# Reworked last column block, split of transpose moves between engines in the first block, finer interleaving of ScalarE copies, and a normalisation tail run per quad instead of per pair

A Trainium2 kernel in raw Bass, reviewed for correctness before it was run.

## The reference

~~~python
import numpy as np
import jax
import jax.numpy as jnp
def _softmax(x, axis=-1):
    return jax.nn.softmax(x, axis=axis)
def _gelu(x):
    return jax.nn.gelu(x, approximate=True)
def _silu(x):
    return jax.nn.silu(x)
def _sigmoid(x):
    return jax.nn.sigmoid(x)
def _layernorm(x, axis=-1, eps=1e-05):
    m = jnp.mean(x, axis=axis, keepdims=True)
    v = jnp.var(x, axis=axis, keepdims=True)
    return (x - m) / jnp.sqrt(v + eps)
def _scatter_add(tgt, idx, src, axis=0):
    return tgt.at[idx].add(src)
def _segment_sum(src, seg, n):
    return jax.ops.segment_sum(src, seg, n)
kernel_name = 'mk_adj_resnorm_d1_adj_r2_208f80'
def setup_inputs(seed: int=0):
    np.random.seed(seed)
    _w = jnp.asarray
    def _rec_inputs():
        import jax
        import jax.numpy as jnp
        _gk = jax.random.key(seed)
        x = 0.0001732 + 1 * jax.random.normal(jax.random.fold_in(_gk, 1), (5120, 64), jnp.float32)
        _a = jax.random.bernoulli(jax.random.fold_in(_gk, 2), 0.00078125, (5120, 5120))
        _af = _a.astype(jnp.float32)
        _af = _af * jax.random.uniform(jax.random.fold_in(_gk, 3), (5120, 5120), jnp.float32, 0.05, 0.02)
        adj = _af
        return (x, adj)
    x, adj = _rec_inputs()
    def _L0_gnn_setup():
        import jax, jax.numpy as jnp
        import numpy as np
        N_USERS = 2048
        N_ITEMS = 3072
        EMB = 64
        LN_EPS = 1e-05
        key = jax.random.key(seed)
        ks = jax.random.split(key, 10)
        N = N_USERS + N_ITEMS
        ego = jax.random.normal(ks[0], (N, EMB), jnp.float32)
        adj = (jax.random.uniform(ks[1], (N, N), jnp.float32) < 0.01).astype(jnp.float32) * 0.02
        xav = float(np.sqrt(6.0 / (EMB + EMB)))
        W_u = jax.random.uniform(ks[2], (EMB, EMB), jnp.float32, -xav, xav)
        W_i = jax.random.uniform(ks[3], (EMB, EMB), jnp.float32, -xav, xav)
        diag_u = jax.random.uniform(ks[4], (N_USERS,), jnp.float32, 0.99, 1.01)
        diag_i = jax.random.uniform(ks[5], (N_ITEMS,), jnp.float32, 0.99, 1.01)
        par_u = jax.random.uniform(ks[6], (2,), jnp.float32, 0.0, 0.99)
        par_i = jax.random.uniform(ks[7], (2,), jnp.float32, 0.0, 0.99)
        ln_gamma = jnp.ones((EMB,), jnp.float32)
        ln_beta = jnp.zeros((EMB,), jnp.float32)
        return {'ego_embeddings': ego, 'adj': adj, 'W_u': W_u, 'diag_u': diag_u, 'par_u': par_u, 'W_i': W_i, 'diag_i': diag_i, 'par_i': par_i, 'ln_gamma': ln_gamma, 'ln_beta': ln_beta}
    _L0_gnn_all = _L0_gnn_setup()
    _L0_gnn_in = {k: v for k, v in _L0_gnn_all.items() if k in ('W_u', 'diag_u', 'par_u', 'W_i', 'diag_i', 'par_i', 'ln_gamma', 'ln_beta')}
    del _L0_gnn_all
    return {'x': x, 'adj': adj, 'L0_gnn_W_u': _L0_gnn_in['W_u'], 'L0_gnn_diag_u': _L0_gnn_in['diag_u'], 'L0_gnn_par_u': _L0_gnn_in['par_u'], 'L0_gnn_W_i': _L0_gnn_in['W_i'], 'L0_gnn_diag_i': _L0_gnn_in['diag_i'], 'L0_gnn_par_i': _L0_gnn_in['par_i'], 'L0_gnn_ln_gamma': _L0_gnn_in['ln_gamma'], 'L0_gnn_ln_beta': _L0_gnn_in['ln_beta']}
def reference(x, adj, L0_gnn_W_u, L0_gnn_diag_u, L0_gnn_par_u, L0_gnn_W_i, L0_gnn_diag_i, L0_gnn_par_i, L0_gnn_ln_gamma, L0_gnn_ln_beta):
    import jax
    import jax.numpy as jnp
    def _L0_gnn_ref(ego_embeddings, adj, W_u, diag_u, par_u, W_i, diag_i, par_i, ln_gamma, ln_beta):
        import jax, jax.numpy as jnp
        import numpy as np
        N_USERS = 2048
        N_ITEMS = 3072
        EMB = 64
        LN_EPS = 1e-05
        nu = diag_u.shape[0]
        res = ego_embeddings
        ego_u = ego_embeddings[:nu]
        ego_i = ego_embeddings[nu:]
        u = par_u[0] * par_u[1] * (diag_u[:, None] * ego_u @ W_u) + ego_u
        i = par_i[0] * par_i[1] * (diag_i[:, None] * ego_i @ W_i) + ego_i
        e = jnp.concatenate([u, i], axis=0)
        h = adj @ (adj.T @ e)
        mu = jnp.mean(h, axis=-1, keepdims=True)
        var = jnp.var(h, axis=-1, keepdims=True)
        out = (h - mu) * jax.lax.rsqrt(var + LN_EPS) * ln_gamma + ln_beta + res
        return out
    x = _layernorm(x + _L0_gnn_ref(x, adj, L0_gnn_W_u, L0_gnn_diag_u, L0_gnn_par_u, L0_gnn_W_i, L0_gnn_diag_i, L0_gnn_par_i, L0_gnn_ln_gamma, L0_gnn_ln_beta), axis=-1)
    return x
_drawn_inputs = setup_inputs
def setup_inputs(seed=0):
    import zlib
    import numpy as np
    out = dict(_drawn_inputs(seed))
    spreads = {'L0_gnn_ln_gamma': (1.0, 0.2), 'L0_gnn_ln_beta': (0.0, 0.1)}
    factors = {'L0_gnn_diag_u': 8.0, 'L0_gnn_W_i': 6.328, 'L0_gnn_diag_i': 8.0}
    for name, (base, spread) in spreads.items():
        noise = np.random.default_rng([zlib.crc32(name.encode()), seed]).standard_normal(out[name].shape)
        drawn = base * np.exp(spread * noise) if base else spread * noise
        out[name] = jnp.asarray(drawn.astype(out[name].dtype))
    for name, factor in factors.items():
        out[name] = (out[name] * factor).astype(out[name].dtype)
    return out
~~~

## The kernel before

This version passed the check below.

~~~python
from contextlib import ExitStack
import concourse.bass as bass
from concourse import mybir
F32 = mybir.dt.float32
BF16 = mybir.dt.bfloat16
ALU = mybir.AluOpType
ACT = mybir.ActivationFunctionType
AX_X = mybir.AxisListType.X
P = 128
S = 32
R = P // S
V = 4
QUAD = P * V
BLOCK = 512
M = BLOCK // P
EPS = 1e-5
PARTS = [(a, (a + d) % R) for d in range(R) for a in range(R)]
SHARES = ((8, 8, 0), (6, 6, 4))
T_AFTER = (4, 5)
def build(nc, x, adj, W_u, diag_u, par_u, W_i, diag_i, par_i, gamma, beta, out):
    N, D = x.shape
    NU = diag_u.shape[0]
    QUADS = N // QUAD
    PAIRS = QUADS // 2
    LAST = PAIRS - 1
    VQ = 2 * LAST
    BLOCKS = N // BLOCK
    UQ = NU // QUAD
    UP = UQ // 2
    G = 2 * V
    assert N % (2 * QUAD) == 0 and N % BLOCK == 0 and NU % (2 * QUAD) == 0 and 2 * D == P
    x_rows = x.rearrange("(q p v) f -> p q v f", p=P, v=V)
    out_rows = out.rearrange("(q p v) f -> p q v f", p=P, v=V)
    adj_rows = adj.rearrange("(q p v) c -> q p v c", p=P, v=V)
    with ExitStack() as ctx:
        def sb(name, shape, dt=F32):
            return ctx.enter_context(nc.sbuf_tensor(name, shape, dt))
        def sem(name):
            return ctx.enter_context(nc.semaphore(name))
        raw = sb("raw", [P, QUADS, V, BLOCK])
        adjT = sb("adjT", [P, QUADS, R, QUAD])
        squares = sb("squares", [P, 2, R, QUAD])
        x_sb = sb("x_sb", [P, QUADS, V, D])
        e_sb = sb("e_sb", [P, QUADS, V, D])
        tT_sb = sb("tT_sb", [P, BLOCK])
        t_sb = sb("t_sb", [P, M, D])
        ident = sb("ident", [P, P])
        centre = sb("centre", [P, 2, D])
        w2 = sb("w2", [P, 2, P])
        zeros = sb("zeros", [P, 512], BF16)
        scale = sb("scale", [P, QUADS, V])
        par = sb("par", [P, 2, 2])
        par01 = sb("par01", [P, 2])
        gb = sb("gb", [P, 2, D])
        eps = sb("eps", [P, 1])
        stat = sb("stat", [P, PAIRS, 7, G])
        xT = adjT[:, 2 * LAST:QUADS, :, :].rearrange("p q i n -> p (q i) n")[:, 0:PAIRS, :]
        yT = e_sb[:, :, :, :].rearrange("p (b q) v f -> p b (q v f)", q=2)
        hT = raw[:, 0:2, :, :].rearrange("p q v c -> p (q v) c")[:, 0:PAIRS, :]
        h_ps = ctx.enter_context(nc.psum_tensor("h_ps", [P, PAIRS, 512], F32))
        t_ps = ctx.enter_context(nc.psum_tensor("t_ps", [P, BLOCK], F32))
        tr_ps = ctx.enter_context(nc.psum_tensor("tr_ps", [P, 2, 512], F32))
        raw_loaded = [sem(f"raw_loaded{q}") for q in range(QUADS)]
        x_loaded = sem("x_loaded")
        w_loaded = sem("w_loaded")
        scale_loaded = sem("scale_loaded")
        gb_loaded = sem("gb_loaded")
        w2_zeroed = sem("w2_zeroed")
        ident_zeroed = sem("ident_zeroed")
        ident_ready = sem("ident_ready")
        centre_set = sem("centre_set")
        centre_ready = sem("centre_ready")
        constants_ready = sem("constants_ready")
        xT_done = sem("xT_done")
        xT_copied = sem("xT_copied")
        yT_done = sem("yT_done")
        yT_copied = sem("yT_copied")
        y_done = sem("y_done")
        y_scaled = sem("y_scaled")
        par_ready = sem("par_ready")
        scale_ready = sem("scale_ready")
        e_ready = sem("e_ready")
        x2_ready = sem("x2_ready")
        quad_gathered = sem("quad_gathered")
        pair_spread = sem("pair_spread")
        quad_squared = sem("quad_squared")
        vector_moved = sem("vector_moved")
        scalar_moved = sem("scalar_moved")
        rest_moved = [sem(f"rest_moved{k}") for k in range(2)]
        REST = 16 * SHARES[1][2]
        tile_turned = sem("tile_turned")
        tile_stored = sem("tile_stored")
        gather_done = sem("gather_done")
        gather_copied = sem("gather_copied")
        t_turned = sem("t_turned")
        t_ready = sem("t_ready")
        hT_copied = sem("hT_copied")
        h_centred = sem("h_centred")
        squared1 = sem("squared1")
        summed1 = sem("summed1")
        rooted1 = sem("rooted1")
        inverted1 = sem("inverted1")
        scaled1 = sem("scaled1")
        times_gamma = sem("times_gamma")
        affine_done = sem("affine_done")
        summed2 = sem("summed2")
        centred2 = sem("centred2")
        squared2 = sem("squared2")
        varied2 = sem("varied2")
        rooted2 = sem("rooted2")
        inverted2 = sem("inverted2")
        out_ready = sem("out_ready")
        out_stored = sem("out_stored")
        block = ctx.enter_context(nc.Block())
        def wait(eng, s, n):
            if not isinstance(n, int) or n > 0:
                eng.wait_ge(s, n)
        def couple(b, c):
            return 2 * b + c // 2, 2 * (c % 2)
        def first(j):
            return isinstance(j, int) and j == 0
        def later_quads(j):
            return range(T_AFTER[0 if first(j) else 1] + 1, VQ)
        def shares(j):
            v, a, d = SHARES[0 if first(j) else 1]
            return PARTS[:v], PARTS[v:v + a], PARTS[v + a:]
        def part(q, k, i, to):
            return squares[S * i:S * i + S, k, to, :], adjT[S * to:S * to + S, q, i, :]
        @block.sync
        def _(sp):
            def load(j, q):
                if q < VQ:
                    if isinstance(j, int) and j == 1:
                        sp.wait_ge(quad_gathered, q + 1)
                    wait(sp, quad_squared, (j - 1) * VQ + q + 1)
                else:
                    wait(sp, tile_turned, (j - 1) * G + V * (q - VQ + 1))
                sp.dma_start(raw[:, q, :, :], adj_rows[q, :, :, bass.ds(j * BLOCK, BLOCK)])\
                    .then_inc(raw_loaded[q], 16)
            def move(j, q):
                for i, to in shares(j)[2]:
                    src, dst = part(q, q % 2, i, to)
                    sp.dma_start(dst, src).then_inc(rest_moved[q % 2], 16)
            sp.dma_start(x_sb[:, :, :, :], x_rows).then_inc(x_loaded, 16)
            sp.wait_ge(w2_zeroed, 1)
            for k, w in enumerate((W_u, W_i)):
                for a in range(2):
                    sp.dma_start(w2[D * a:D * a + D, k, D * a:D * a + D], w).then_inc(w_loaded, 16)
            for q in range(QUADS):
                load(0, q)
            def whole_block(j):
                for q in range(QUADS):
                    load(j + 1, q)
                    if q < VQ and not first(j):
                        move(j, q)
            whole_block(0)
            with sp.Fori(1, BLOCKS - 1) as j:
                whole_block(j)
            for q in range(VQ):
                sp.wait_ge(quad_squared, (BLOCKS - 1) * VQ + q + 1)
                move(BLOCKS - 1, q)
            for b in range(PAIRS):
                sp.wait_ge(out_ready, b + 1)
                sp.dma_start(out_rows[:, 2 * b:2 * b + 2, :, :], e_sb[:, 2 * b:2 * b + 2, :, :])\
                    .then_inc(out_stored, 16)
            sp.wait_ge(out_stored, 16 * PAIRS)
        @block.gpsimd
        def _(pool):
            nc.gpsimd.memset(ident[:, :], 0.0).then_inc(ident_zeroed, 1)
            nc.gpsimd.memset(w2[:, :, :], 0.0).then_inc(w2_zeroed, 1)
            pool.wait_ge(ident_zeroed, 1)
            nc.gpsimd.affine_select(out=ident[:, :], in_=ident[:, :], compare_op=ALU.not_equal, fill=1.0,
                                    base=0, pattern=[[-1, P]], channel_multiplier=1).then_inc(ident_ready, 1)
            for b in range(PAIRS):
                pool.wait_ge(y_scaled, b + 1)
                s = e_sb[:, 2 * b:2 * b + 2, :, :]
                nc.gpsimd.tensor_tensor(s, s, x_sb[:, 2 * b:2 * b + 2, :, :], ALU.add).then_inc(e_ready, 1)
            for k, g in enumerate((gamma, beta)):
                pool.dma_start(gb[:, k, :], g.partition_broadcast(P)).then_inc(gb_loaded, 16)
            pool.wait_ge(e_ready, PAIRS)
            x2 = x_sb[:, :, :, :].rearrange("p q v f -> p (q v) f")
            nc.gpsimd.tensor_tensor(x2, x2, x2, ALU.add).then_inc(x2_ready, 1)
            pool.wait_ge(gb_loaded, 16 * 2)
            pool.wait_ge(x2_ready, 1)
            nc.gpsimd.tensor_tensor(x2, x2, gb[:, 1:2, :].to_broadcast([P, QUADS * V, D]), ALU.add)\
                .then_inc(x2_ready, 1)
            nc.gpsimd.memset(centre[:, :, :], 0.0).then_inc(centre_set, 1)
            pool.wait_ge(centre_set, 1)
            for a in range(2):
                nc.gpsimd.memset(centre[D * a:D * a + D, a, :], -1.0 / D).then_inc(centre_set, 1)
            pool.wait_ge(centre_set, 3)
            cc = centre[:, :, :].rearrange("p a f -> p (a f)")
            nc.gpsimd.tensor_tensor(cc, cc, ident[:, :], ALU.add).then_inc(centre_ready, 1)
            for b in range(PAIRS):
                pool.wait_ge(scaled1, b + 1)
                if b == 0:
                    pool.wait_ge(x2_ready, 2)
                z = e_sb[:, 2 * b:2 * b + 2, :, :].rearrange("p q v f -> p (q v) f")
                nc.gpsimd.tensor_tensor(z, z, gb[:, 0:1, :].to_broadcast([P, G, D]), ALU.mult).then_inc(times_gamma, 1)
                pool.wait_ge(times_gamma, b + 1)
                nc.gpsimd.tensor_tensor(z, z, x2[:, G * b:G * b + G, :], ALU.add).then_inc(affine_done, 1)
        @block.scalar
        def _(act):
            for k, p in enumerate((par_u, par_i)):
                act.dma_start(par[:, k, :], p.partition_broadcast(P)).then_inc(scale_loaded, 16)
            for a, b, d in ((0, UQ, diag_u), (UQ, QUADS, diag_i)):
                act.dma_start(scale[:, a:b, :], d.rearrange("(q p v) -> p q v", p=P, v=V)).then_inc(scale_loaded, 16)
            for b in range(PAIRS):
                act.wait_ge(xT_done, b + 1)
                nc.scalar.copy(xT[:, b, :], h_ps[:, b, :]).then_inc(xT_copied, 1)
            for b in range(PAIRS):
                act.wait_ge(yT_done, b + 1)
                nc.scalar.copy(yT[:, b, :], h_ps[:, b, :]).then_inc(yT_copied, 1)
            def move(j, q):
                act.wait_ge(quad_squared, j * VQ + q + 1)
                last = None
                for i, to in shares(j)[1]:
                    src, dst = part(q, q % 2, i, to)
                    before, last = last, nc.scalar.copy(dst, src)
                last.then_inc(scalar_moved, 1)
                if first(j):
                    before.then_inc(rest_moved[q % 2], REST)
            def store(j, u):
                act.wait_ge(tile_turned, j * G + u + 1)
                nc.scalar.copy(adjT[:, VQ + u // V, :, P * (u % V):P * (u % V) + P],
                               tr_ps[:, u % 2, :].rearrange("p (m r) -> p m r", r=P)).then_inc(tile_stored, 1)
            for q in range(VQ):
                if q not in later_quads(0):
                    move(0, q)
            for u in range(G):
                store(0, u)
            for q in later_quads(0):
                move(0, q)
            for q in range(VQ):
                if q not in later_quads(1):
                    move(1, q)
            with act.Fori(2, BLOCKS) as j:
                for u in range(G):
                    store(j - 1, u)
                for q in later_quads(1):
                    move(j - 1, q)
                for q in range(VQ):
                    if q not in later_quads(1):
                        move(j, q)
            for u in range(G):
                store(BLOCKS - 1, u)
            for q in later_quads(BLOCKS - 1):
                move(BLOCKS - 1, q)
            act.wait_ge(constants_ready, 2)
            def rows(b):
                return e_sb[:, 2 * b:2 * b + 2, :, :].rearrange("p q v f -> p (q v f)")
            def root(b, of, to):
                return nc.scalar.activation(stat[:, b, to, :], stat[:, b, of, :], ACT.Sqrt,
                                            bias=eps[:, :], scale=1.0 / D)
            for n in range(PAIRS + 2):
                if n < PAIRS:
                    act.wait_ge(pair_spread, PAIRS * (BLOCKS - 1) + n + 1)
                    nc.scalar.copy(hT[:, n, :], h_ps[:, n, :]).then_inc(hT_copied, 1)
                    act.wait_ge(h_centred, n + 1)
                    nc.scalar.activation(rows(n), h_ps[:, n, :], ACT.Square).then_inc(squared1, 1)
                    act.wait_ge(summed1, n + 1)
                    root(n, 0, 1).then_inc(rooted1, 1)
                if 0 <= n - 1 < PAIRS:
                    act.wait_ge(centred2, n)
                    nc.scalar.activation(h_ps[:, n - 1, :], rows(n - 1), ACT.Square).then_inc(squared2, 1)
                if 0 <= n - 2:
                    act.wait_ge(varied2, n - 1)
                    root(n - 2, 4, 5).then_inc(rooted2, 1)
        @block.vector
        def _(dve):
            nc.vector.memset(zeros[:, :], 0.0).then_inc(constants_ready, 1)
            nc.vector.memset(eps[:, :], EPS).then_inc(constants_ready, 1)
            def square(j, q):
                k = q % 2
                dve.wait_ge(raw_loaded[q], 16 * (j + 1))
                if k == 0 and not first(j):
                    dve.wait_ge(pair_spread, (j - 1) * PAIRS + q // 2 + 1)
                n = j * VQ + q - 1
                wait(dve, vector_moved, n)
                wait(dve, scalar_moved, n)
                wait(dve, rest_moved[k], REST * (j * (VQ // 2) + q // 2))
                nc.vector.transpose(squares[:, k, :, :].rearrange("p t (a r) -> p a t r", r=S),
                                    raw[:, q, :, :].rearrange("p v (m t c) -> p (v m) t c", t=R, c=S))\
                    .then_inc(quad_squared, 1)
            def move(j, q):
                dve.wait_ge(quad_squared, j * VQ + q + 1)
                for i, to in shares(j)[0]:
                    src, dst = part(q, q % 2, i, to)
                    last = nc.vector.tensor_copy(dst, src)
                last.then_inc(vector_moved, 1)
            def finish_t(j):
                dve.wait_ge(gather_done, j + 1)
                nc.vector.tensor_copy(tT_sb[:, :], t_ps[:, :]).then_inc(gather_copied, 1)
                for half in range(2):
                    dve.wait_ge(t_turned, 2 * j + half + 1)
                    nc.vector.tensor_reduce(
                        t_sb[:, 2 * half:2 * half + 2, :],
                        tr_ps[:, half, 0:2 * P].rearrange("p (m s f) -> p m f s", m=2, s=2),
                        AX_X, ALU.add).then_inc(t_ready, 1)
            EARLY = range(1)
            for q in EARLY:
                square(0, q)
                move(0, q)
            dve.wait_ge(scale_loaded, 16 * 4)
            nc.vector.tensor_tensor(par01[:, :], par[:, :, 0], par[:, :, 1], ALU.mult).then_inc(par_ready, 1)
            dve.wait_ge(par_ready, 1)
            for k, (a, b) in enumerate(((0, UQ), (UQ, QUADS))):
                nc.vector.tensor_scalar(scale[:, a:b, :], scale[:, a:b, :], par01[:, k:k + 1], None,
                                        ALU.mult).then_inc(scale_ready, 1)
            dve.wait_ge(scale_ready, 2)
            for b in range(PAIRS):
                dve.wait_ge(y_done, b + 1)
                s = scale[:, 2 * b:2 * b + 2, :].rearrange("p q v -> p (q v)").unsqueeze(2).to_broadcast([P, G, D])
                nc.vector.tensor_tensor(e_sb[:, 2 * b:2 * b + 2, :, :].rearrange("p q v f -> p (q v) f"),
                                        h_ps[:, b, :].rearrange("p (g f) -> p g f", f=D), s,
                                        ALU.mult).then_inc(y_scaled, 1)
            def whole_block(j):
                for q in range(VQ):
                    if not (first(j) and q in EARLY):
                        square(j, q)
                        move(j, q)
                    if q + 1 == later_quads(j)[0]:
                        finish_t(j)
            whole_block(0)
            with dve.Fori(1, BLOCKS) as j:
                whole_block(j)
            def over_row(b, k):
                return stat[:, b, k, :].unsqueeze(2).to_broadcast([P, G, D])
            def bank(b):
                return h_ps[:, b, :].rearrange("p (g f) -> p g f", f=D)
            def rows(b):
                return e_sb[:, 2 * b:2 * b + 2, :, :].rearrange("p q v f -> p (q v) f")
            def first_norm(b):
                dve.wait_ge(squared1, b + 1)
                nc.vector.tensor_reduce(stat[:, b, 0, :], rows(b), AX_X, ALU.add).then_inc(summed1, 1)
                dve.wait_ge(rooted1, b + 1)
                nc.vector.reciprocal(stat[:, b, 2, :], stat[:, b, 1, :]).then_inc(inverted1, 1)
                dve.wait_ge(inverted1, b + 1)
                nc.vector.tensor_tensor(rows(b), bank(b), over_row(b, 2), ALU.mult).then_inc(scaled1, 1)
            def second_mean(b):
                dve.wait_ge(affine_done, b + 1)
                nc.vector.tensor_reduce(stat[:, b, 3, :], rows(b), AX_X, ALU.add).then_inc(summed2, 1)
                dve.wait_ge(summed2, b + 1)
                nc.vector.scalar_tensor_tensor(rows(b), over_row(b, 3), -1.0 / D, rows(b), ALU.mult, ALU.add)\
                    .then_inc(centred2, 1)
            def second_norm(b):
                dve.wait_ge(squared2, b + 1)
                nc.vector.tensor_reduce(stat[:, b, 4, :], bank(b), AX_X, ALU.add).then_inc(varied2, 1)
                dve.wait_ge(rooted2, b + 1)
                nc.vector.reciprocal(stat[:, b, 6, :], stat[:, b, 5, :]).then_inc(inverted2, 1)
                dve.wait_ge(inverted2, b + 1)
                nc.vector.tensor_tensor(rows(b), rows(b), over_row(b, 6), ALU.mult).then_inc(out_ready, 1)
            for n in range(PAIRS + 2):
                if n < PAIRS:
                    first_norm(n)
                if 0 <= n - 1 < PAIRS:
                    second_mean(n - 1)
                if 0 <= n - 2:
                    second_norm(n - 2)
        @block.tensor
        def _(pe):
            pe.wait_ge(ident_ready, 1)
            pe.wait_ge(x_loaded, 16)
            for b in range(PAIRS):
                for c in range(4):
                    q, v = couple(b, c)
                    last = nc.tensor.transpose(h_ps[:, b, P * c:P * c + P],
                                               x_sb[:, q, v:v + 2, :].rearrange("p v f -> p (v f)"), ident[:, :])
                last.then_inc(xT_done, 1)
            pe.wait_ge(w_loaded, 16 * 4)
            for b in range(PAIRS):
                pe.wait_ge(xT_copied, b + 1)
                nc.tensor.matmul(h_ps[:, b, :], w2[:, 0 if b < UP else 1, :], xT[:, b, :],
                                 start=True, stop=True).then_inc(yT_done, 1)
            for b in range(PAIRS):
                pe.wait_ge(yT_copied, b + 1)
                for c in range(4):
                    last = nc.tensor.transpose(h_ps[:, b, P * c:P * c + P], yT[:, b, P * c:P * c + P], ident[:, :])
                last.then_inc(y_done, 1)
            def gather(j, b, c):
                q, v = couple(b, c)
                if c % 2 == 0:
                    pe.wait_ge(raw_loaded[q], 16 * (j + 1))
                for k in range(2):
                    last = nc.tensor.matmul(t_ps[D * k:D * k + D, :], e_sb[:, q, v + k, :], raw[:, q, v + k, :],
                                            start=(b == 0 and c == 0), stop=(b == LAST and c == 3))
                if b == LAST and c == 3:
                    last.then_inc(gather_done, 1)
                elif c % 2 == 1 and b < LAST and isinstance(j, int):
                    last.then_inc(quad_gathered, 1)
            def turn_tile(j, u):
                if u >= 2:
                    pe.wait_ge(tile_stored, j * G + u - 1)
                for m in range(M):
                    last = nc.tensor.transpose(tr_ps[:, u % 2, P * m:P * m + P],
                                               raw[:, VQ + u // V, u % V, P * m:P * m + P], ident[:, :])
                last.then_inc(tile_turned, 1)
            def turn_t(j, half):
                if half == 0:
                    pe.wait_ge(gather_copied, j + 1)
                pe.wait_ge(tile_stored, j * G + half + 1)
                for m in range(2):
                    last = nc.tensor.transpose(tr_ps[:, half, P * m:P * m + P],
                                               tT_sb[:, P * (2 * half + m):P * (2 * half + m + 1)], ident[:, :])
                last.then_inc(t_turned, 1)
            def spread(j, b, m):
                if m == 0 and b < LAST:
                    pe.wait_ge(vector_moved, j * VQ + 2 * b + 2)
                    pe.wait_ge(scalar_moved, j * VQ + 2 * b + 2)
                    for k in range(2):
                        pe.wait_ge(rest_moved[k], REST * (j * (VQ // 2) + b + 1))
                if m == 0 and b == LAST:
                    pe.wait_ge(tile_stored, (j + 1) * G)
                for k in range(2):
                    if b < LAST:
                        cols = adjT[:, 2 * b + k, :, :].rearrange("p i (v m r) -> p m v i r", v=V, m=M)[:, m, :, :, :]
                    else:
                        cols = adjT[:, 2 * b + k, m, :]
                    last = nc.tensor.matmul(h_ps[D * k:D * k + D, b, :], t_sb[:, m, :], cols,
                                            start=False, stop=(m == M - 1), skip_group_check=True)
                if m == M - 1:
                    last.then_inc(pair_spread, 1)
            def turn_over(j, more):
                def gather_more(c):
                    if more:
                        gather(j + 1, 0, c)
                turn_tile(j, 0)
                turn_tile(j, 1)
                turn_t(j, 0)
                turn_t(j, 1)
                gather_more(0)
                for half in range(2):
                    pe.wait_ge(t_ready, 2 * j + half + 1)
                    turn_tile(j, 2 + half)
                gather_more(1)
                turn_tile(j, 4)
                spread(j, 0, 0)
                turn_tile(j, 5)
                gather_more(2)
                spread(j, 0, 1)
                turn_tile(j, 6)
                gather_more(3)
                spread(j, 0, 2)
                turn_tile(j, 7)
                spread(j, 0, 3)
            for b in range(PAIRS):
                pe.wait_ge(e_ready, b + 1)
                for c in range(4):
                    gather(0, b, c)
            pe.wait_ge(constants_ready, 2)
            for b in range(PAIRS):
                nc.tensor.matmul(h_ps[:, b, :], zeros[:, 0:P], zeros[:, :], start=True, stop=True)
            with pe.Fori(1, BLOCKS) as j:
                turn_over(j - 1, True)
                for b in range(1, PAIRS):
                    for c in range(4):
                        gather(j, b, c)
                        spread(j - 1, b, c)
            def centre_h(b):
                if b == 0:
                    pe.wait_ge(centre_ready, 1)
                pe.wait_ge(hT_copied, b + 1)
                rows = h_ps[:, b, :].rearrange("p (s v f) -> p v s f", s=2, v=V)
                for v in range(V):
                    last = nc.tensor.matmul(rows[:, v, :, :], hT[:, b, P * v:P * v + P], centre[:, :, :],
                                            start=True, stop=True)
                last.then_inc(h_centred, 1)
            turn_over(BLOCKS - 1, False)
            for b in range(1, PAIRS):
                for m in range(M):
                    spread(BLOCKS - 1, b, m)
                centre_h(b - 1)
            centre_h(LAST)
_NAMES = ["x", "adj", "L0_gnn_W_u", "L0_gnn_diag_u", "L0_gnn_par_u", "L0_gnn_W_i", "L0_gnn_diag_i",
          "L0_gnn_par_i", "L0_gnn_ln_gamma", "L0_gnn_ln_beta"]
def kernel(**inputs):
    import numpy as np
    import concourse.bacc as bacc
    from concourse.bass_utils import run_bass_kernel_spmd
    nc = bacc.Bacc("TRN2", target_bir_lowering=False, num_devices=1)
    arrays, args = {}, []
    for name in _NAMES:
        a = np.ascontiguousarray(inputs[name])
        arrays[f"in_{name}"] = a
        args.append(nc.dram_tensor(f"in_{name}", a.shape, mybir.dt.from_np(a.dtype), kind="ExternalInput").ap())
    out = nc.dram_tensor("out_0", inputs["x"].shape, F32, kind="ExternalOutput").ap()
    build(nc, *args, out)
    r = run_bass_kernel_spmd(nc, [arrays], core_ids=[0])
    return r.results[0]["out_0"]
~~~

## The change

The last column block now sends all ten quads through the VectorE 32x32 transpose and the three-way moves, so TensorE no longer turns the last two quads there and goes straight to the final spread. Tiles turned by TensorE are stored in the same layout as the moved quads, so one `cols` view serves every pair. In the first block the sync queue takes its share of moves from quad 5 on, and ScalarE interleaves its copies with the tile stores so that TensorE waits less. The two layer norms at the end run on ten quads instead of five pairs, with the second squares in spare `raw` space, to shorten the pipelined tail.

~~~diff
--- before.py
+++ after.py
@@ -15,8 +15,9 @@
 M = BLOCK // P
 EPS = 1e-5
 PARTS = [(a, (a + d) % R) for d in range(R) for a in range(R)]
 SHARES = ((8, 8, 0), (6, 6, 4))
+LOADED = 5
 T_AFTER = (4, 5)
 def build(nc, x, adj, W_u, diag_u, par_u, W_i, diag_i, par_i, gamma, beta, out):
     N, D = x.shape
     NU = diag_u.shape[0]
@@ -52,11 +53,12 @@
         par = sb("par", [P, 2, 2])
         par01 = sb("par01", [P, 2])
         gb = sb("gb", [P, 2, D])
         eps = sb("eps", [P, 1])
-        stat = sb("stat", [P, PAIRS, 7, G])
+        stat = sb("stat", [P, QUADS, 7, V])
         xT = adjT[:, 2 * LAST:QUADS, :, :].rearrange("p q i n -> p (q i) n")[:, 0:PAIRS, :]
         yT = e_sb[:, :, :, :].rearrange("p (b q) v f -> p b (q v f)", q=2)
+        squares2 = raw[:, 2:4, :, :].rearrange("p q v (a n) -> p (q v a) n", a=2)[:, 0:QUADS, :]
         hT = raw[:, 0:2, :, :].rearrange("p q v c -> p (q v) c")[:, 0:PAIRS, :]
         h_ps = ctx.enter_context(nc.psum_tensor("h_ps", [P, PAIRS, 512], F32))
         t_ps = ctx.enter_context(nc.psum_tensor("t_ps", [P, BLOCK], F32))
         tr_ps = ctx.enter_context(nc.psum_tensor("tr_ps", [P, 2, 512], F32))
@@ -118,12 +120,18 @@
         def couple(b, c):
             return 2 * b + c // 2, 2 * (c % 2)
         def first(j):
             return isinstance(j, int) and j == 0
+        def last_block(j):
+            return isinstance(j, int) and j == BLOCKS - 1
+        def early_quads(j):
+            return range(T_AFTER[0 if first(j) else 1] + 1)
         def later_quads(j):
-            return range(T_AFTER[0 if first(j) else 1] + 1, VQ)
-        def shares(j):
-            v, a, d = SHARES[0 if first(j) else 1]
+            return range(T_AFTER[0 if first(j) else 1] + 1, QUADS if last_block(j) else VQ)
+        def early_shares(j, q):
+            return first(j) and q < LOADED
+        def shares(j, q):
+            v, a, d = SHARES[0 if early_shares(j, q) else 1]
             return PARTS[:v], PARTS[v:v + a], PARTS[v + a:]
         def part(q, k, i, to):
             return squares[S * i:S * i + S, k, to, :], adjT[S * to:S * to + S, q, i, :]
         @block.sync
@@ -137,9 +145,9 @@
                     wait(sp, tile_turned, (j - 1) * G + V * (q - VQ + 1))
                 sp.dma_start(raw[:, q, :, :], adj_rows[q, :, :, bass.ds(j * BLOCK, BLOCK)])\
                     .then_inc(raw_loaded[q], 16)
             def move(j, q):
-                for i, to in shares(j)[2]:
+                for i, to in shares(j, q)[2]:
                     src, dst = part(q, q % 2, i, to)
                     sp.dma_start(dst, src).then_inc(rest_moved[q % 2], 16)
             sp.dma_start(x_sb[:, :, :, :], x_rows).then_inc(x_loaded, 16)
             sp.wait_ge(w2_zeroed, 1)
@@ -150,21 +158,20 @@
                 load(0, q)
             def whole_block(j):
                 for q in range(QUADS):
                     load(j + 1, q)
-                    if q < VQ and not first(j):
+                    if q < VQ:
                         move(j, q)
             whole_block(0)
             with sp.Fori(1, BLOCKS - 1) as j:
                 whole_block(j)
-            for q in range(VQ):
+            for q in range(QUADS):
                 sp.wait_ge(quad_squared, (BLOCKS - 1) * VQ + q + 1)
                 move(BLOCKS - 1, q)
-            for b in range(PAIRS):
-                sp.wait_ge(out_ready, b + 1)
-                sp.dma_start(out_rows[:, 2 * b:2 * b + 2, :, :], e_sb[:, 2 * b:2 * b + 2, :, :])\
-                    .then_inc(out_stored, 16)
-            sp.wait_ge(out_stored, 16 * PAIRS)
+            for q in range(QUADS):
+                sp.wait_ge(out_ready, q + 1)
+                sp.dma_start(out_rows[:, q, :, :], e_sb[:, q, :, :]).then_inc(out_stored, 16)
+            sp.wait_ge(out_stored, 16 * QUADS)
         @block.gpsimd
         def _(pool):
             nc.gpsimd.memset(ident[:, :], 0.0).then_inc(ident_zeroed, 1)
             nc.gpsimd.memset(w2[:, :, :], 0.0).then_inc(w2_zeroed, 1)
@@ -190,16 +197,16 @@
                 nc.gpsimd.memset(centre[D * a:D * a + D, a, :], -1.0 / D).then_inc(centre_set, 1)
             pool.wait_ge(centre_set, 3)
             cc = centre[:, :, :].rearrange("p a f -> p (a f)")
             nc.gpsimd.tensor_tensor(cc, cc, ident[:, :], ALU.add).then_inc(centre_ready, 1)
-            for b in range(PAIRS):
-                pool.wait_ge(scaled1, b + 1)
-                if b == 0:
-                    pool.wait_ge(x2_ready, 2)
-                z = e_sb[:, 2 * b:2 * b + 2, :, :].rearrange("p q v f -> p (q v) f")
-                nc.gpsimd.tensor_tensor(z, z, gb[:, 0:1, :].to_broadcast([P, G, D]), ALU.mult).then_inc(times_gamma, 1)
-                pool.wait_ge(times_gamma, b + 1)
-                nc.gpsimd.tensor_tensor(z, z, x2[:, G * b:G * b + G, :], ALU.add).then_inc(affine_done, 1)
+            pool.wait_ge(x2_ready, 2)
+            for q in range(QUADS):
+                pool.wait_ge(scaled1, q + 1)
+                z = e_sb[:, q, :, :]
+                nc.gpsimd.tensor_tensor(z, z, gb[:, 0:1, :].to_broadcast([P, V, D]), ALU.mult).then_inc(times_gamma, 1)
+                pool.wait_ge(times_gamma, q + 1)
+                nc.gpsimd.tensor_tensor(z, z, x_sb[:, q, :, :], ALU.add).then_inc(affine_done, 1)
+        HELD = 3
         @block.scalar
         def _(act):
             for k, p in enumerate((par_u, par_i)):
                 act.dma_start(par[:, k, :], p.partition_broadcast(P)).then_inc(scale_loaded, 16)
@@ -210,60 +217,67 @@
                 nc.scalar.copy(xT[:, b, :], h_ps[:, b, :]).then_inc(xT_copied, 1)
             for b in range(PAIRS):
                 act.wait_ge(yT_done, b + 1)
                 nc.scalar.copy(yT[:, b, :], h_ps[:, b, :]).then_inc(yT_copied, 1)
-            def move(j, q):
-                act.wait_ge(quad_squared, j * VQ + q + 1)
-                last = None
-                for i, to in shares(j)[1]:
-                    src, dst = part(q, q % 2, i, to)
-                    before, last = last, nc.scalar.copy(dst, src)
-                last.then_inc(scalar_moved, 1)
-                if first(j):
-                    before.then_inc(rest_moved[q % 2], REST)
+            def move(j, q, a=0, b=R * R):
+                mine = shares(j, q)[1]
+                for n in range(a, min(b, len(mine))):
+                    if n == 0:
+                        act.wait_ge(quad_squared, j * VQ + q + 1)
+                    src, dst = part(q, q % 2, *mine[n])
+                    copied = nc.scalar.copy(dst, src)
+                    if n == len(mine) - 2 and early_shares(j, q):
+                        copied.then_inc(rest_moved[q % 2], REST)
+                    if n == len(mine) - 1:
+                        copied.then_inc(scalar_moved, 1)
             def store(j, u):
                 act.wait_ge(tile_turned, j * G + u + 1)
-                nc.scalar.copy(adjT[:, VQ + u // V, :, P * (u % V):P * (u % V) + P],
-                               tr_ps[:, u % 2, :].rearrange("p (m r) -> p m r", r=P)).then_inc(tile_stored, 1)
-            for q in range(VQ):
-                if q not in later_quads(0):
-                    move(0, q)
-            for u in range(G):
-                store(0, u)
-            for q in later_quads(0):
-                move(0, q)
-            for q in range(VQ):
-                if q not in later_quads(1):
-                    move(1, q)
+                nc.scalar.copy(adjT[:, VQ + u // V, :, (u % V) * P:(u % V) * P + P].rearrange("p i (m r) -> p m i r", m=M),
+                               tr_ps[:, u % 2, :].rearrange("p (m i r) -> p m i r", m=M, i=R)).then_inc(tile_stored, 1)
+            def early(j):
+                for q in early_quads(j)[:-1]:
+                    move(j, q)
+                move(j, early_quads(j)[-1], 0, HELD)
+            def over(j):
+                store(j, 0)
+                store(j, 1)
+                move(j, early_quads(j)[-1], HELD)
+                store(j, 2)
+                store(j, 3)
+                for u in range(V, G):
+                    move(j, later_quads(j)[0], 2 * (u - V), 2 * (u - V) + 2)
+                    store(j, u)
+                move(j, later_quads(j)[0], 2 * V)
+                for q in later_quads(j)[1:]:
+                    move(j, q)
+            early(0)
+            over(0)
+            early(1)
             with act.Fori(2, BLOCKS) as j:
-                for u in range(G):
-                    store(j - 1, u)
-                for q in later_quads(1):
-                    move(j - 1, q)
-                for q in range(VQ):
-                    if q not in later_quads(1):
-                        move(j, q)
-            for u in range(G):
-                store(BLOCKS - 1, u)
+                over(j - 1)
+                early(j)
+            move(BLOCKS - 1, early_quads(BLOCKS - 1)[-1], HELD)
             for q in later_quads(BLOCKS - 1):
                 move(BLOCKS - 1, q)
             act.wait_ge(constants_ready, 2)
-            def rows(b):
-                return e_sb[:, 2 * b:2 * b + 2, :, :].rearrange("p q v f -> p (q v f)")
-            def root(b, of, to):
-                return nc.scalar.activation(stat[:, b, to, :], stat[:, b, of, :], ACT.Sqrt,
+            def rows(q):
+                return e_sb[:, q, :, :].rearrange("p v f -> p (v f)")
+            def root(q, of, to):
+                return nc.scalar.activation(stat[:, q, to, :], stat[:, q, of, :], ACT.Sqrt,
                                             bias=eps[:, :], scale=1.0 / D)
-            for n in range(PAIRS + 2):
-                if n < PAIRS:
-                    act.wait_ge(pair_spread, PAIRS * (BLOCKS - 1) + n + 1)
-                    nc.scalar.copy(hT[:, n, :], h_ps[:, n, :]).then_inc(hT_copied, 1)
-                    act.wait_ge(h_centred, n + 1)
-                    nc.scalar.activation(rows(n), h_ps[:, n, :], ACT.Square).then_inc(squared1, 1)
+            for n in range(QUADS + 2):
+                if n < QUADS:
+                    if n % 2 == 0:
+                        act.wait_ge(pair_spread, PAIRS * (BLOCKS - 1) + n // 2 + 1)
+                        nc.scalar.copy(hT[:, n // 2, :], h_ps[:, n // 2, :]).then_inc(hT_copied, 1)
+                        act.wait_ge(h_centred, n // 2 + 1)
+                        nc.scalar.activation(e_sb[:, n:n + 2, :, :].rearrange("p q v f -> p (q v f)"),
+                                             h_ps[:, n // 2, :], ACT.Square).then_inc(squared1, 1)
                     act.wait_ge(summed1, n + 1)
                     root(n, 0, 1).then_inc(rooted1, 1)
-                if 0 <= n - 1 < PAIRS:
+                if 0 <= n - 1 < QUADS:
                     act.wait_ge(centred2, n)
-                    nc.scalar.activation(h_ps[:, n - 1, :], rows(n - 1), ACT.Square).then_inc(squared2, 1)
+                    nc.scalar.activation(squares2[:, n - 1, :], rows(n - 1), ACT.Square).then_inc(squared2, 1)
                 if 0 <= n - 2:
                     act.wait_ge(varied2, n - 1)
                     root(n - 2, 4, 5).then_inc(rooted2, 1)
         @block.vector
@@ -283,9 +297,9 @@
                                     raw[:, q, :, :].rearrange("p v (m t c) -> p (v m) t c", t=R, c=S))\
                     .then_inc(quad_squared, 1)
             def move(j, q):
                 dve.wait_ge(quad_squared, j * VQ + q + 1)
-                for i, to in shares(j)[0]:
+                for i, to in shares(j, q)[0]:
                     src, dst = part(q, q % 2, i, to)
                     last = nc.vector.tensor_copy(dst, src)
                 last.then_inc(vector_moved, 1)
             def finish_t(j):
@@ -296,10 +310,10 @@
                     nc.vector.tensor_reduce(
                         t_sb[:, 2 * half:2 * half + 2, :],
                         tr_ps[:, half, 0:2 * P].rearrange("p (m s f) -> p m f s", m=2, s=2),
                         AX_X, ALU.add).then_inc(t_ready, 1)
-            EARLY = range(1)
-            for q in EARLY:
+            LANDED = range(1)
+            for q in LANDED:
                 square(0, q)
                 move(0, q)
             dve.wait_ge(scale_loaded, 16 * 4)
             nc.vector.tensor_tensor(par01[:, :], par[:, :, 0], par[:, :, 1], ALU.mult).then_inc(par_ready, 1)
@@ -314,47 +328,51 @@
                 nc.vector.tensor_tensor(e_sb[:, 2 * b:2 * b + 2, :, :].rearrange("p q v f -> p (q v) f"),
                                         h_ps[:, b, :].rearrange("p (g f) -> p g f", f=D), s,
                                         ALU.mult).then_inc(y_scaled, 1)
             def whole_block(j):
-                for q in range(VQ):
-                    if not (first(j) and q in EARLY):
+                for q in early_quads(j):
+                    if not (first(j) and q in LANDED):
                         square(j, q)
                         move(j, q)
-                    if q + 1 == later_quads(j)[0]:
-                        finish_t(j)
+                finish_t(j)
+                for q in later_quads(j):
+                    square(j, q)
+                    move(j, q)
             whole_block(0)
-            with dve.Fori(1, BLOCKS) as j:
+            with dve.Fori(1, BLOCKS - 1) as j:
                 whole_block(j)
-            def over_row(b, k):
-                return stat[:, b, k, :].unsqueeze(2).to_broadcast([P, G, D])
-            def bank(b):
-                return h_ps[:, b, :].rearrange("p (g f) -> p g f", f=D)
-            def rows(b):
-                return e_sb[:, 2 * b:2 * b + 2, :, :].rearrange("p q v f -> p (q v) f")
-            def first_norm(b):
-                dve.wait_ge(squared1, b + 1)
-                nc.vector.tensor_reduce(stat[:, b, 0, :], rows(b), AX_X, ALU.add).then_inc(summed1, 1)
-                dve.wait_ge(rooted1, b + 1)
-                nc.vector.reciprocal(stat[:, b, 2, :], stat[:, b, 1, :]).then_inc(inverted1, 1)
-                dve.wait_ge(inverted1, b + 1)
-                nc.vector.tensor_tensor(rows(b), bank(b), over_row(b, 2), ALU.mult).then_inc(scaled1, 1)
-            def second_mean(b):
-                dve.wait_ge(affine_done, b + 1)
-                nc.vector.tensor_reduce(stat[:, b, 3, :], rows(b), AX_X, ALU.add).then_inc(summed2, 1)
-                dve.wait_ge(summed2, b + 1)
-                nc.vector.scalar_tensor_tensor(rows(b), over_row(b, 3), -1.0 / D, rows(b), ALU.mult, ALU.add)\
+            whole_block(BLOCKS - 1)
+            def over_row(q, k):
+                return stat[:, q, k, :].unsqueeze(2).to_broadcast([P, V, D])
+            def bank(q):
+                return h_ps[:, q // 2, 256 * (q % 2):256 * (q % 2) + 256].rearrange("p (v f) -> p v f", f=D)
+            def first_norm(q):
+                rows = e_sb[:, q, :, :]
+                dve.wait_ge(squared1, q // 2 + 1)
+                nc.vector.tensor_reduce(stat[:, q, 0, :], rows, AX_X, ALU.add).then_inc(summed1, 1)
+                dve.wait_ge(rooted1, q + 1)
+                nc.vector.reciprocal(stat[:, q, 2, :], stat[:, q, 1, :]).then_inc(inverted1, 1)
+                dve.wait_ge(inverted1, q + 1)
+                nc.vector.tensor_tensor(rows, bank(q), over_row(q, 2), ALU.mult).then_inc(scaled1, 1)
+            def second_mean(q):
+                rows = e_sb[:, q, :, :]
+                dve.wait_ge(affine_done, q + 1)
+                nc.vector.tensor_reduce(stat[:, q, 3, :], rows, AX_X, ALU.add).then_inc(summed2, 1)
+                dve.wait_ge(summed2, q + 1)
+                nc.vector.scalar_tensor_tensor(rows, over_row(q, 3), -1.0 / D, rows, ALU.mult, ALU.add)\
                     .then_inc(centred2, 1)
-            def second_norm(b):
-                dve.wait_ge(squared2, b + 1)
-                nc.vector.tensor_reduce(stat[:, b, 4, :], bank(b), AX_X, ALU.add).then_inc(varied2, 1)
-                dve.wait_ge(rooted2, b + 1)
-                nc.vector.reciprocal(stat[:, b, 6, :], stat[:, b, 5, :]).then_inc(inverted2, 1)
-                dve.wait_ge(inverted2, b + 1)
-                nc.vector.tensor_tensor(rows(b), rows(b), over_row(b, 6), ALU.mult).then_inc(out_ready, 1)
-            for n in range(PAIRS + 2):
-                if n < PAIRS:
+            def second_norm(q):
+                rows = e_sb[:, q, :, :]
+                dve.wait_ge(squared2, q + 1)
+                nc.vector.tensor_reduce(stat[:, q, 4, :], squares2[:, q, :].rearrange("p (v f) -> p v f", f=D), AX_X, ALU.add).then_inc(varied2, 1)
+                dve.wait_ge(rooted2, q + 1)
+                nc.vector.reciprocal(stat[:, q, 6, :], stat[:, q, 5, :]).then_inc(inverted2, 1)
+                dve.wait_ge(inverted2, q + 1)
+                nc.vector.tensor_tensor(rows, rows, over_row(q, 6), ALU.mult).then_inc(out_ready, 1)
+            for n in range(QUADS + 2):
+                if n < QUADS:
                     first_norm(n)
-                if 0 <= n - 1 < PAIRS:
+                if 0 <= n - 1 < QUADS:
                     second_mean(n - 1)
                 if 0 <= n - 2:
                     second_norm(n - 2)
         @block.tensor
@@ -397,50 +415,45 @@
                 last.then_inc(tile_turned, 1)
             def turn_t(j, half):
                 if half == 0:
                     pe.wait_ge(gather_copied, j + 1)
-                pe.wait_ge(tile_stored, j * G + half + 1)
+                if not last_block(j):
+                    pe.wait_ge(tile_stored, j * G + half + 1)
                 for m in range(2):
                     last = nc.tensor.transpose(tr_ps[:, half, P * m:P * m + P],
                                                tT_sb[:, P * (2 * half + m):P * (2 * half + m + 1)], ident[:, :])
                 last.then_inc(t_turned, 1)
             def spread(j, b, m):
-                if m == 0 and b < LAST:
+                if m == 0 and (b < LAST or last_block(j)):
                     pe.wait_ge(vector_moved, j * VQ + 2 * b + 2)
                     pe.wait_ge(scalar_moved, j * VQ + 2 * b + 2)
                     for k in range(2):
                         pe.wait_ge(rest_moved[k], REST * (j * (VQ // 2) + b + 1))
-                if m == 0 and b == LAST:
+                elif m == 0:
                     pe.wait_ge(tile_stored, (j + 1) * G)
                 for k in range(2):
-                    if b < LAST:
-                        cols = adjT[:, 2 * b + k, :, :].rearrange("p i (v m r) -> p m v i r", v=V, m=M)[:, m, :, :, :]
-                    else:
-                        cols = adjT[:, 2 * b + k, m, :]
+                    cols = adjT[:, 2 * b + k, :, :].rearrange("p i (v m r) -> p m v i r", v=V, m=M)[:, m, :, :, :]
                     last = nc.tensor.matmul(h_ps[D * k:D * k + D, b, :], t_sb[:, m, :], cols,
                                             start=False, stop=(m == M - 1), skip_group_check=True)
                 if m == M - 1:
                     last.then_inc(pair_spread, 1)
-            def turn_over(j, more):
-                def gather_more(c):
-                    if more:
-                        gather(j + 1, 0, c)
+            def turn_over(j):
                 turn_tile(j, 0)
                 turn_tile(j, 1)
                 turn_t(j, 0)
                 turn_t(j, 1)
-                gather_more(0)
+                gather(j + 1, 0, 0)
                 for half in range(2):
                     pe.wait_ge(t_ready, 2 * j + half + 1)
                     turn_tile(j, 2 + half)
-                gather_more(1)
+                gather(j + 1, 0, 1)
                 turn_tile(j, 4)
                 spread(j, 0, 0)
                 turn_tile(j, 5)
-                gather_more(2)
+                gather(j + 1, 0, 2)
                 spread(j, 0, 1)
                 turn_tile(j, 6)
-                gather_more(3)
+                gather(j + 1, 0, 3)
                 spread(j, 0, 2)
                 turn_tile(j, 7)
                 spread(j, 0, 3)
             for b in range(PAIRS):
@@ -450,9 +463,9 @@
             pe.wait_ge(constants_ready, 2)
             for b in range(PAIRS):
                 nc.tensor.matmul(h_ps[:, b, :], zeros[:, 0:P], zeros[:, :], start=True, stop=True)
             with pe.Fori(1, BLOCKS) as j:
-                turn_over(j - 1, True)
+                turn_over(j - 1)
                 for b in range(1, PAIRS):
                     for c in range(4):
                         gather(j, b, c)
                         spread(j - 1, b, c)
@@ -464,13 +477,16 @@
                 for v in range(V):
                     last = nc.tensor.matmul(rows[:, v, :, :], hT[:, b, P * v:P * v + P], centre[:, :, :],
                                             start=True, stop=True)
                 last.then_inc(h_centred, 1)
-            turn_over(BLOCKS - 1, False)
-            for b in range(1, PAIRS):
+            turn_t(BLOCKS - 1, 0)
+            turn_t(BLOCKS - 1, 1)
+            pe.wait_ge(t_ready, 2 * BLOCKS)
+            for b in range(PAIRS):
                 for m in range(M):
                     spread(BLOCKS - 1, b, m)
-                centre_h(b - 1)
+                if b > 0:
+                    centre_h(b - 1)
             centre_h(LAST)
 _NAMES = ["x", "adj", "L0_gnn_W_u", "L0_gnn_diag_u", "L0_gnn_par_u", "L0_gnn_W_i", "L0_gnn_diag_i",
           "L0_gnn_par_i", "L0_gnn_ln_gamma", "L0_gnn_ln_beta"]
 def kernel(**inputs):
~~~

## The check

The check is the build for the chip, then a run in the instruction-level simulator with its race detector on. The run must end, and the outputs must be finite and agree with the reference within bounds. The ways it can end:

A. it passes
B. a data race: two accesses to the same memory (SBUF, PSUM or DRAM) that nothing orders, a PSUM bank conflict among them
C. a semaphore race: a wait that different increments can meet, or an increment or clear that is not ordered with a wait and can change what the wait sees
D. deadlock or hang: instructions wait on each other for ever, whether the build finds the cycle, the simulator stops, or the run times out
E. NaN or inf turns up in an output or on the way
F. wrong values: finite, but they differ from the reference by more than the check allows
G. a read of memory that was never written or still holds another tile's data, or an access out of bounds
H. the build refuses the kernel: no space, an operand or instruction that the hardware rules do not allow, or a check of the builder such as low-precision accumulation
I. the chip stops the program with an error

## The review, before the run

Sizes: QUADS=10, PAIRS=5, LAST=4, VQ=8, BLOCKS=10, G=8, REST=64.

**Last block, quads 8 and 9.** This is the newest path.
- Early quads are 0..5 and later quads are 6..9, so `quad_squared`, `vector_moved` and `scalar_moved` each end at 9*8+10 = 82.
- `spread(9,4,0)` waits for 72+8+2 = 82 on the two move counters. It waits for `rest_moved[k]` >= 64*(36+5) = 64*41, and each parity gets 36+5 groups of 64.
- Overwriting `adjT[8..9]`: `square(9,8)` waits for `pair_spread` >= 8*5+5 = 45, which is the end of `spread(8,4,3)`. ScalarE and sync wait on `quad_squared`, which follows it.
- `raw_loaded[8]` >= 160 matches ten loads.

**Layout.** The moves give `adjT[c,q,i,v*128+m*32+r] = raw[32i+r,q,v,m*128+c]`. The new store views the destination as "p i (m r) -> p m i r" and the source as "p (m i r)". Row 32i+r of tile m therefore lands at the same address. The shared `cols` view is right for pair 4 in every block.

**Wait removed in `turn_t` for the last block.** The earlier readers of `tr_ps` are `store(8,6)` and `store(8,7)`. `spread(8,4,0)`, earlier on TensorE, has already waited for `tile_stored` >= 72. The VectorE reads of block 8 are covered by `t_ready`. `t_sb` is rewritten only after `t_turned`, behind every `spread(8,...)`.

**First-block shares.**
- Quads 0..4 get +64 on `rest_moved` from ScalarE at n = 6 of 8. Quads 5..7 get four DMAs of 16.
- Mixed increments stay ordered. The quad 6 DMAs follow `square(0,6)`, which waits for 192 (quads 0, 2, 4). The quad 7 DMAs follow `square(0,7)`, which waits for quads 1, 3, 5.
- `move(0,q)` on sync sits behind the `quad_squared` wait in `load(1,q)`. `quad_gathered` depends on no move of sync or ScalarE, so sync cannot block there.

**Split ScalarE moves.**
- `HELD` cuts quad 4 in block 0 and quad 5 afterwards. The boundary agrees across `early(1)` and the loop's `over(j - 1)`, and the last block finishes it explicitly.
- Each copy is issued once. For a six-copy share, `scalar_moved` fires in the u=6 step and the remaining ranges are empty.
- `squares[k]` cannot be overwritten meanwhile, because `square(j,q)` waits for `scalar_moved` to include q-2.

**Deadlock.**
- `store(j,4)` now follows two copies of quad 6 (quad 5 in block 0), which need `square` after `finish_t(j)`. That needs `turn_t(j,1)`, hence only `tile_stored` >= 8j+2, met by stores 0 and 1.
- `turn_tile(j,4)` needs 8j+3, met by `store(j,2)` after the copies held back by `HELD`, which wait on nothing new.
- `turn_tile(j,6)` needs `store(j,4)`, whose square needs only quads up to 4 moved. No cycle remains.

**Normalisation tail.**
- `squared1` and `h_centred` count pairs and are waited with q//2+1 or n//2+1. All other statistics count quads.
- ScalarE at step n needs `centred2` >= n and `varied2` >= n-1. VectorE supplies both at step n, `varied2` from `squared2` produced at ScalarE step n-1.
- `squares2` occupies `raw[2..3]` and `hT` occupies `raw[0]` and the start of `raw[1]`, so they are disjoint. The last readers of `raw[2..3]` precede `pair_spread` 46 and `quad_squared` 82, both waited by ScalarE.
- PSUM: VectorE reads bank q//2 after `squared1`. ScalarE has by then left that bank, and TensorE writes only other banks. Moving the second squares to SBUF avoids overwriting the other half of the pair's bank.
- `bank(q)` at column 256*(q%2) matches "p (s v f)" in `centre_h`.
- Pool waits for `x2_ready` 2 and then follows `scaled1` quad by quad.
- Output: ten stores, with a final wait for 160.

**Build.** There is no new allocation, since `stat` has the same size. The new ScalarE destination has three free dimensions, as the VectorE transpose and matmul operands already do. Arithmetic is unchanged.

The least trusted place is the ScalarE order in `over`, together with the last-block counters. Both close with the numbers above.

Chances: A 88%, B 4%, C 1%, D 3%, E 0.5%, F 1.5%, G 0.5%, H 1%, I 0.5%.
Forecast: A

## The result

The version passed the check.

## An earlier try

An earlier version of this change failed with a data race:

~~~text
PsumBankConflict: PSUM bank conflict (core 0): DVE READ(h_ps) and the earlier Activation READ(h_ps) both use PSUM bank 0, partitions 0-31, and nothing orders them: the earlier instruction is Activation instruction #592 and engine DVE is only synchronized with Activation instructions through #591. Two engines may not access one 2048-byte PSUM bank within the same 32-partition quadrant at the same time, reads included and whether or not their bytes overlap (here partitions 0-127 on Activation and 0-127 on DVE): the bank is one single-ported RAM per partition and the hardware does not arbitrate. On trn2 the NEFF runs to completion and NRT reports TRAINIUM_NC_ERROR_TYPE_PSUM_COLLISION (NRT_EXEC_COMPLETED_WITH_ERR, code 1004), a colliding read can return corrupted data and a colliding Activation or DVE write is mostly dropped; measured for every pairing of a PE write, an Activation read or write and a DVE read or write in one block, clean across quadrants and across banks. Order the two with a semaphore wait, or put them on different banks. (neuron-cc's scheduler fences such pairs, in a pass concourse does not run; Tile serializes the accesses to each PSUM bank.)
[cut]
~~~

From that version to this one:

~~~diff
--- before.py
+++ after.py
@@ -57,6 +57,7 @@
         stat = sb("stat", [P, QUADS, 7, V])
         xT = adjT[:, 2 * LAST:QUADS, :, :].rearrange("p q i n -> p (q i) n")[:, 0:PAIRS, :]
         yT = e_sb[:, :, :, :].rearrange("p (b q) v f -> p b (q v f)", q=2)
+        squares2 = raw[:, 2:4, :, :].rearrange("p q v (a n) -> p (q v a) n", a=2)[:, 0:QUADS, :]
         hT = raw[:, 0:2, :, :].rearrange("p q v c -> p (q v) c")[:, 0:PAIRS, :]
         h_ps = ctx.enter_context(nc.psum_tensor("h_ps", [P, PAIRS, 512], F32))
         t_ps = ctx.enter_context(nc.psum_tensor("t_ps", [P, BLOCK], F32))
@@ -260,8 +261,6 @@
             act.wait_ge(constants_ready, 2)
             def rows(q):
                 return e_sb[:, q, :, :].rearrange("p v f -> p (v f)")
-            def bank(q):
-                return h_ps[:, q // 2, 256 * (q % 2):256 * (q % 2) + 256]
             def root(q, of, to):
                 return nc.scalar.activation(stat[:, q, to, :], stat[:, q, of, :], ACT.Sqrt,
                                             bias=eps[:, :], scale=1.0 / D)
@@ -271,12 +270,13 @@
                         act.wait_ge(pair_spread, PAIRS * (BLOCKS - 1) + n // 2 + 1)
                         nc.scalar.copy(hT[:, n // 2, :], h_ps[:, n // 2, :]).then_inc(hT_copied, 1)
                         act.wait_ge(h_centred, n // 2 + 1)
-                    nc.scalar.activation(rows(n), bank(n), ACT.Square).then_inc(squared1, 1)
+                        nc.scalar.activation(e_sb[:, n:n + 2, :, :].rearrange("p q v f -> p (q v f)"),
+                                             h_ps[:, n // 2, :], ACT.Square).then_inc(squared1, 1)
                     act.wait_ge(summed1, n + 1)
                     root(n, 0, 1).then_inc(rooted1, 1)
                 if 0 <= n - 1 < QUADS:
                     act.wait_ge(centred2, n)
-                    nc.scalar.activation(bank(n - 1), rows(n - 1), ACT.Square).then_inc(squared2, 1)
+                    nc.scalar.activation(squares2[:, n - 1, :], rows(n - 1), ACT.Square).then_inc(squared2, 1)
                 if 0 <= n - 2:
                     act.wait_ge(varied2, n - 1)
                     root(n - 2, 4, 5).then_inc(rooted2, 1)
@@ -347,7 +347,7 @@
                 return h_ps[:, q // 2, 256 * (q % 2):256 * (q % 2) + 256].rearrange("p (v f) -> p v f", f=D)
             def first_norm(q):
                 rows = e_sb[:, q, :, :]
-                dve.wait_ge(squared1, q + 1)
+                dve.wait_ge(squared1, q // 2 + 1)
                 nc.vector.tensor_reduce(stat[:, q, 0, :], rows, AX_X, ALU.add).then_inc(summed1, 1)
                 dve.wait_ge(rooted1, q + 1)
                 nc.vector.reciprocal(stat[:, q, 2, :], stat[:, q, 1, :]).then_inc(inverted1, 1)
@@ -363,7 +363,7 @@
             def second_norm(q):
                 rows = e_sb[:, q, :, :]
                 dve.wait_ge(squared2, q + 1)
-                nc.vector.tensor_reduce(stat[:, q, 4, :], bank(q), AX_X, ALU.add).then_inc(varied2, 1)
+                nc.vector.tensor_reduce(stat[:, q, 4, :], squares2[:, q, :].rearrange("p (v f) -> p v f", f=D), AX_X, ALU.add).then_inc(varied2, 1)
                 dve.wait_ge(rooted2, q + 1)
                 nc.vector.reciprocal(stat[:, q, 6, :], stat[:, q, 5, :]).then_inc(inverted2, 1)
                 dve.wait_ge(inverted2, q + 1)
~~~

## Which parts matter

Each of these was run through the same check:

- the change without its part at lines 300 to 407 (from `EARLY = range(1)`) of the kernel before: was refused by the build ("AssertionError: tensor_reduce output free size mismatch: expected 8 elements per partition for axis=X, but output has 4 elements. Input shape: (128, 8, 64), output shape: (128, 4) /   line 498, in kernel: build(nc, *args, out) /   line 283, in build: @block.vector")

## Why

**The normalisation tail, which the earlier try decides.** The earlier try failed with `DVE READ(h_ps) and the earlier Activation READ(h_ps) both use PSUM bank 0`. The diff from that version to this one touches only the tail, so the conflict lay there.

One `h_ps` bank holds two quads (`bank(q)` is half of `h_ps[:, q // 2, ...]`). In the earlier try ScalarE squared each quad separately. In code order ScalarE runs `root(0, 0, 1).then_inc(rooted1, 1)` and then, at n = 1, goes straight to the Square of `bank(1)`, with no wait between. VectorE waits `rooted1` >= 1 and then reads `bank(0)` for `scaled1`. It is ordered behind the root and not behind the next Square. That fits "only synchronized with Activation instructions through #591" against #592. The match to these two instructions is read from code order; the message does not name them.

This version makes two changes there:
- One Square covers the whole bank: `h_ps[:, n // 2, :], ACT.Square).then_inc(squared1, 1)`. VectorE waits `dve.wait_ge(squared1, q // 2 + 1)`, so ScalarE has finished with the bank before VectorE reads either half. The Trainium skill page on PSUM states why disjoint columns do not help: engines collide per bank and 32-partition quadrant.
- The second squares go to `squares2` in SBUF. In the earlier try ScalarE wrote them to `bank(n - 1)`. By code order the write for quad 0 was ordered, since `centred2` >= 1 comes after quad 1's `scaled1` on VectorE. The write for quad 1 was not: it follows `centred2` >= 2, and right after raising that count VectorE reads quad 0's squares in the same bank for `varied2`, behind `squared2` >= 1 alone. Whether the detector would also have reported that pair is not shown; the printed text gives only the read pair.

TensorE stays clear. After `h_centred` b+1 it writes only later banks.

**Memory of `squares2`.** It starts at `raw[2]` and takes 10 × 256 elements, so it ends inside `raw[3]`. `hT` takes 5 × 512 elements from `raw[0]` and ends inside `raw[1]`. ScalarE has already followed `quad_squared` and `pair_spread`, which lie behind the last VectorE and TensorE reads of that space.

**The last block.**
- VectorE ends its loop at BLOCKS - 1 and calls `whole_block(BLOCKS - 1)` with a Python integer, so `later_quads` runs to quad 9.
- Each of the two move counters ends at 9·8 + 10 = 82, which `spread(9, 4, 0)` waits for.
- Each `rest_moved[k]` ends at 64·41, also waited for.
- Had the VectorE loop kept its old bound without that integer call, `last_block` would be false there, quads 8 and 9 would never be squared, and these waits could not be met (not run).

**One layout for `adjT`.** TensorE-turned tiles are now stored through "p i (m r) -> p m i r", so row 32i+r of tile m lands where the moves put it. The old store with the new `cols` view would multiply `t_sb[:, m, :]` with the wrong elements of `adj` (not run).

**Mixed increments on `rest_moved`.** In block 0, quads 0 to 4 are counted by ScalarE and 5 to 7 by DMAs. Quad 6's DMAs follow `square(0, 6)`, which waits 192. Quad 7's follow `square(0, 7)`, which waits 192 on the other semaphore. No wait can be met by the wrong increments.

**ScalarE order.** `store(j, 0)` and `store(j, 1)` come before any copy of a later quad. Of the stores in block j, `turn_t` waits for no others, and VectorE squares later quads only after `finish_t(j)`.

**What is not settled.** The run without lines 300 to 407 was refused because VectorE's old reduction expects 8 groups and `stat` now holds 4. It shows that the shape of `stat` and the VectorE tail must change together and says nothing about ordering or values. No shown run isolates the share split, the held copies, the store layout or the removed wait in `turn_t`. For those, only the full version's pass and the counts above speak.

## On a chip

The PSUM skill page describes bank collisions on silicon as wrong data plus status 1004; the race detector found none left, and the semaphore order in the code supports that. Accuracy of the two Sqrt steps on the chip's tables stays open: the ScalarE page gives sqrt a loose budget, and nothing shown says how closely the simulator models it. No chip run is shown.

## The review in hindsight

The forecast was right. The deciding step was "VectorE reads bank q//2 after `squared1`. ScalarE has by then left that bank, and TensorE writes only other banks." That is the property the earlier try lacked. The review also noted that `squared1` counts pairs while the other statistics count quads, and checked the pair-counted waits against their unit.

One reason was wrong. It said that moving the second squares to SBUF "avoids overwriting the other half of the pair's bank". A per-quad write would touch only its own 256 columns. The danger is ScalarE writing one half while VectorE reads the other, which is a bank conflict and not an overwrite.

The review named the ScalarE order in `over` and the last-block counters as least trusted. The earlier try's failure came from the tail, where work had moved from pairs to quads while PSUM banks still held pairs. That place deserved the warning more.

## What to carry to other kernels

When a stage is cut into smaller pieces, compare the new piece with the PSUM bank: if two pieces share a bank, a per-piece semaphore does not by itself keep two engines apart, even for reads of disjoint columns. Check whether one engine has finished with the whole bank, with no later unordered access to it, when it signals the other, or whether one engine's operand can move to SBUF. After such a cut, write down the unit each semaphore counts and check every wait and every shared statistics tile against it.
